# A change to a kernel

A Trainium2 kernel in raw Bass. Each change is traced through the code before it is run; then its result is given, and at the end why.

## The inputs

From the reference program:

~~~python
kernel_name = 'mk_adj_preln_d2_adj_r2_05ae72'
_drawn_inputs = setup_inputs
def setup_inputs(seed: int=0):
    np.random.seed(seed)
    _w = jnp.asarray
    def _rec_inputs():
        import jax
        import jax.numpy as jnp
        _gk = jax.random.key(seed)
        x = -0.0005207 + 1.001 * jax.random.normal(jax.random.fold_in(_gk, 1), (4096, 128), jnp.float32)
        _a = jax.random.bernoulli(jax.random.fold_in(_gk, 2), 0.00195312, (4096, 4096))
        _a = jnp.logical_or(_a, jnp.swapaxes(_a, -1, -2))
        _a = jnp.logical_or(_a, jnp.eye(4096, dtype=bool))
        _af = _a.astype(jnp.float32)
        _af = _af * jax.random.uniform(jax.random.fold_in(_gk, 3), (4096, 4096), jnp.float32, 0.05, 1)
        adj = _af
        return (x, adj)
    x, adj = _rec_inputs()
    def _L0_gnn_setup():
        import jax, jax.numpy as jnp
        import numpy as np
        N = 4096
        F_IN = 128
        F_OUT = 128
        key = jax.random.key(seed)
        k1, k2, k3, k4 = jax.random.split(key, 4)
        return {'input': jax.random.normal(k1, (N, F_IN), dtype=jnp.float32), 'adj': jax.random.uniform(k2, (N, N), dtype=jnp.float32), 'weight': jax.random.normal(k3, (F_IN, F_OUT), dtype=jnp.float32) * (1.0 / np.sqrt(F_OUT)), 'bias': jax.random.normal(k4, (F_OUT,), dtype=jnp.float32) * (1.0 / np.sqrt(F_OUT))}
    _L0_gnn_all = _L0_gnn_setup()
    _L0_gnn_in = {k: v for k, v in _L0_gnn_all.items() if k in ('weight', 'bias')}
    del _L0_gnn_all
    def _L1_gnn_setup():
        import jax, jax.numpy as jnp
        import numpy as np
        N = 4096
        D = 128
        CUTOFF = 1.0
        MU = 1.0
        SIGMA = 0.5
        def sensitivity(r, mu, sigma):
            return jnp.exp(-(1.0 / r - 1.0 / mu) ** 2 / (2.0 * sigma * sigma))
        key = jax.random.key(seed)
        k_z, k_d, k_w = jax.random.split(key, 3)
        z = jax.random.normal(k_z, (N, D), dtype=jnp.float32)
        dist_matrix = jax.random.uniform(k_d, (N, N), dtype=jnp.float32) * 2.0 + 0.05
        W = jax.random.normal(k_w, (D, D), dtype=jnp.float32)
        B = jnp.zeros((D,), dtype=jnp.float32)
        return {'z': z, 'dist_matrix': dist_matrix, 'W': W, 'B': B}
    _L1_gnn_all = _L1_gnn_setup()
    _L1_gnn_in = {k: v for k, v in _L1_gnn_all.items() if k in ('W', 'B')}
    del _L1_gnn_all
    return {'x': x, 'adj': adj, 'L0_gnn_weight': _L0_gnn_in['weight'], 'L0_gnn_bias': _L0_gnn_in['bias'], 'L1_gnn_W': _L1_gnn_in['W'], 'L1_gnn_B': _L1_gnn_in['B']}
def setup_inputs(seed=0):
    import zlib
    import numpy as np
    out = dict(_drawn_inputs(seed))
    spreads = {'L1_gnn_B': (0.0, 0.388)}
    factors = {}
    for name, (base, spread) in spreads.items():
        noise = np.random.default_rng([zlib.crc32(name.encode()), seed]).standard_normal(out[name].shape)
        drawn = base * np.exp(spread * noise) if base else spread * noise
        out[name] = jnp.asarray(drawn.astype(out[name].dtype))
    for name, factor in factors.items():
        out[name] = (out[name] * factor).astype(out[name].dtype)
    return out
~~~

## The kernel

This version passes the check below.

~~~python
import concourse.bass as bass
from concourse import mybir
from contextlib import ExitStack
P = 128
Q = 4
R = P // Q
N = 4096
D = 128
QCOLS = N // Q
KB = N // P
SUB = 4
SLAB = SUB * P
SLABS = N // SLAB
CHUNKS = 4
CCOLS = QCOLS // CHUNKS
KC = KB // CHUNKS
GROUPS = SLAB // R
ROW = GROUPS * CCOLS
PIECE = ROW // 2
PASSES = 3
MADE_IN = (((3, 1), (1, 1)), ((0, 1), (1, 0), (2, 1)), ((0, 0), (2, 0), (3, 0)))
BUFFERS = 3
KEPT = MADE_IN[0] + MADE_IN[1]
EPS = 1e-5
TINY = 2.0 ** -60
def graph_layers(nc, x, adj, w0, b0, w1, b1, out):
    f32 = mybir.dt.float32
    ALU, ACT, AX = mybir.AluOpType, mybir.ActivationFunctionType, mybir.AxisListType
    made = nc.dram_tensor("edge_weights", [SLABS, 1 + len(KEPT), P, PIECE], f32, kind="Internal").ap()
    made_at = {half: 1 + i for i, half in enumerate(KEPT)}
    cols_v = adj.rearrange("(s g r) (q c n) -> q g c r s n", g=SLABS, r=R, q=Q, c=CHUNKS)
    x_v = x.rearrange("(q t r) f -> q r t f", q=Q, r=R)
    out_v = out.rearrange("(q t g r) f -> q g r t f", q=Q, g=SLABS, t=SUB)
    ctx = ExitStack()
    with ctx:
        def sb(name, shape, dt=f32):
            return ctx.enter_context(nc.sbuf_tensor(name, shape, dt))
        def pb(name, shape):
            return ctx.enter_context(nc.psum_tensor(name, shape, f32))
        def sem(name):
            return ctx.enter_context(nc.semaphore(name))
        chunk = [sb(f"chunk{c}", [P, ROW]) for c in range(CHUNKS)]
        chunk_t = [sb(f"chunk_t{n}", [P, KC, SLAB]) for n in range(2)]
        odds = [sb(f"odds{n}", [P, PIECE]) for n in range(BUFFERS)]
        recip = [sb(f"recip{n}", [P, PIECE]) for n in range(BUFFERS)]
        tokens = sb("tokens", [P, KB, D])
        support = sb("support", [P, KB, D])
        message = sb("message", [P, KB, D])
        weight = [sb("weight0", [P, D]), sb("weight1", [P, D])]
        bias = [sb("bias0", [P, D]), sb("bias1", [P, D])]
        ident = sb("ident", [P, P])
        tiny = sb("tiny", [P, 1])
        fold = message[:, 0:Q, :]
        row_part = message[:, Q:2 * Q, :].rearrange("p c (g s) -> p c g s", g=SLABS)
        row_sum = message[:, 2 * Q, :]
        degree = sb("degree", [P, KB])
        dinv = sb("dinv", [P, KB])
        dtmp = sb("dtmp", [P, KB])
        dlog = sb("dlog", [P, KB])
        mean = sb("mean", [P, SUB])
        var = sb("var", [P, SUB])
        vlog = sb("vlog", [P, SUB])
        rstd = sb("rstd", [P, SUB])
        rtmp = sb("rtmp", [P, SUB])
        centred = sb("centred", [P, SUB, D])
        hidden = sb("hidden", [P, SUB, D])
        hidden_t = sb("hidden_t", [P, SLAB])
        acc_t = sb("acc_t", [P, SLAB])
        result = sb("result", [P, SUB, D])
        acc = pb("acc", [P, SLAB])
        hbank = pb("hbank", [P, SLAB])
        xbank = pb("xbank", [P, SUB, D])
        inputs_in = sem("inputs_in")
        loaded = [[sem(f"loaded{c}_{h}") for h in range(2)] for c in range(CHUNKS)]
        constants = sem("constants")
        summed = sem("summed")
        parts_added = sem("parts_added")
        folded = sem("folded")
        dve_step = sem("dve_step")
        var_ready = sem("var_ready")
        rstd_seed = sem("rstd_seed")
        small_log = sem("small_log")
        hidden_ready = sem("hidden_ready")
        hidden_turned = sem("hidden_turned")
        hidden_t_ready = sem("hidden_t_ready")
        projected = sem("projected")
        support_raw = sem("support_raw")
        degree_ready = sem("degree_ready")
        dinv_seed = sem("dinv_seed")
        support_ready = sem("support_ready")
        bias_added = sem("bias_added")
        turned = sem("turned")
        multiplied = sem("multiplied")
        acc_out = sem("acc_out")
        acc_turned = sem("acc_turned")
        x1_kept = sem("x1_kept")
        message_ready = sem("message_ready")
        masked = sem("masked")
        complemented = sem("complemented")
        squared = sem("squared")
        ln_done = sem("ln_done")
        inverted = sem("inverted")
        divided = [sem(f"divided{r}") for r in range(BUFFERS)]
        weighed = sem("weighed")
        spilled = [sem(f"spilled{r}") for r in range(BUFFERS)]
        result_ready = sem("result_ready")
        stored = sem("stored")
        block = ctx.enter_context(nc.Block())
        def pieces(t):
            return len(MADE_IN[t])
        def number(piece):
            t, g, r = piece
            return SLABS * sum(pieces(u) for u in range(t)) + pieces(t) * g + r
        def before(t, g, j, lag):
            g, r = g + (t == PASSES - 1) + (j - lag) // pieces(t), (j - lag) % pieces(t)
            if not isinstance(g, int) or 0 <= g < SLABS:
                return t, g, r
            if g >= SLABS or t == 1:
                return None
            return 1, SLABS + g, r
        def started(t, g, j):
            return before(t, g, j, 0)
        def uses(piece):
            t, g, r = piece
            return g + 1 + SLABS * sum(r < pieces(u) for u in range(t))
        def previous(piece):
            t, g, r = piece
            if not isinstance(g, int) or g > 0:
                return t, g - 1, r
            if t == 0 or r >= pieces(t - 1) and t == 1:
                return None
            return t - 1, SLABS - 1, r
        POOL_DIVIDES = ((1, 0), (1, 1), (1, 2), (0, 1), (2, 1))
        def wait_divided(eng, piece):
            eng.wait_ge(divided[piece[2]], uses(piece))
        def wait_spilled(eng, piece):
            eng.wait_ge(spilled[piece[2]], 16 * uses(piece))
        def divide(eng, piece):
            r = piece[2]
            eng.wait_ge(inverted, number(piece) + 1)
            eng.wait_ge(complemented, number(piece) + 1)
            eng.tensor_tensor(odds[r][:, :], odds[r][:, :], recip[r][:, :], ALU.mult).then_inc(divided[r], 1)
        def source(piece):
            c, h = MADE_IN[piece[0]][piece[2]]
            return chunk[c][:, h * PIECE:(h + 1) * PIECE]
        def wait(eng, s, value):
            if not isinstance(value, int) or value > 0:
                eng.wait_ge(s, value)
        def of_slab(t, g):
            tiles = t.rearrange("p (t g) ... -> p g t ...", g=SLABS)
            return tiles[:, g] if isinstance(g, int) else tiles[:, bass.ds(g, 1)].squeeze(1)
        def per_row(t):
            return t.unsqueeze(2).to_broadcast([P, SUB, D])
        def at(view, g, *rest):
            if isinstance(g, int):
                return view[(g,) + rest]
            return view[(bass.ds(g, 1),) + rest].squeeze(0)
        LOAD, KEPT_LOAD = Q * 16, 16
        def quarter(t, q):
            return t[q * R:(q + 1) * R]
        def load(t, g, c, h):
            half = chunk[c][:, h * PIECE:(h + 1) * PIECE]
            if t == PASSES - 1 and (c, h) in KEPT:
                i = KEPT.index((c, h))
                wait_spilled(nc.sync, (0, g, i) if i < pieces(0) else (1, g, i - pieces(0)))
                nc.sync.dma_start(half, at(made, g, made_at[c, h])).then_inc(loaded[c][h], 16)
                return
            for q in (2, 0, 3, 1):
                dst = quarter(half, q).rearrange("r (s n) -> r s n", n=CCOLS)
                nc.sync.dma_start(dst, at(cols_v[q], g, c, slice(None), slice(h * GROUPS // 2, (h + 1) * GROUPS // 2)))\
                  .then_inc(loaded[c][h], 16)
        def wait_loaded(eng, t, g, c, h):
            each = KEPT_LOAD if t == PASSES - 1 and (c, h) in KEPT else LOAD
            eng.wait_ge(loaded[c][h], LOAD * SLABS * t + each * (g + 1))
        SUM_ORDER = (0, 3, 1, 2)
        def slot_summed(eng, g, c):
            eng.wait_ge(summed, CHUNKS * g + SUM_ORDER.index(c) + 1)
        def slot_turned(eng, t, g, c):
            eng.wait_ge(turned, CHUNKS * ((t - 1) * SLABS + g) + c + 1)
        def slot_masked(eng, piece):
            eng.wait_ge(masked, number(piece) + 1)
        @block.sync
        def _(sp):
            def load_inputs():
                for q in range(Q):
                    sp.dma_start(quarter(tokens, q), x_v[q]).then_inc(inputs_in, 16)
                sp.dma_start(weight[0][:, :], w0).then_inc(inputs_in, 16)
                sp.dma_start(weight[1][:, :], w1).then_inc(inputs_in, 16)
                for n, b in enumerate((b0, b1)):
                    sp.dma_start(bias[n][:, :], b.rearrange("(o f) -> o f", o=1).to_broadcast([P, D]))\
                      .then_inc(inputs_in, 16)
            for n, c in enumerate(SUM_ORDER):
                load(0, 0, c, 0)
                load(0, 0, c, 1)
                if n == 0:
                    load_inputs()
            def after_sums(g, t, to):
                slot_summed(sp, g, 0)
                load(t, to, 0, 0)
                load(t, to, 0, 1)
                slot_masked(sp, (0, g, 0))
                load(t, to, 3, 0)
                load(t, to, 3, 1)
                slot_masked(sp, (0, g, 1))
                load(t, to, 1, 0)
                load(t, to, 1, 1)
                slot_summed(sp, g, 2)
                load(t, to, 2, 0)
                load(t, to, 2, 1)
            def after_first(g, t, to):
                for c in range(CHUNKS):
                    slot_turned(sp, 1, g, c)
                    if c == 3:
                        load(t, to, c, 0)
                        load(t, to, c, 1)
                    else:
                        made_h = MADE_IN[1][c][1]
                        load(t, to, c, 1 - made_h)
                        slot_masked(sp, (1, g, c))
                        load(t, to, c, made_h)
            def store(g):
                sp.wait_ge(result_ready, g + 1)
                for q in range(Q):
                    sp.dma_start(at(out_v[q], g), quarter(result, q)).then_inc(stored, 16)
            def after_second(g):
                inside = not isinstance(g, int)
                for r, c in enumerate((0, 2, 3)):
                    if inside or 0 <= g < SLABS - 1:
                        slot_turned(sp, 2, g, c)
                        load(2, g + 1, c, 1)
                    if inside or g < SLABS - 2:
                        slot_masked(sp, (2, g + 1, r))
                        load(2, g + 2, c, 0)
                    if r == 0 and (inside or 0 <= g < SLABS - 1):
                        slot_turned(sp, 2, g, 1)
                        load(2, g + 1, 1, 0)
                        load(2, g + 1, 1, 1)
            with sp.Fori(0, SLABS - 1) as g:
                after_sums(g, 0, g + 1)
            after_sums(SLABS - 1, 1, 0)
            with sp.Fori(0, SLABS - 1) as g:
                after_first(g, 1, g + 1)
            after_first(SLABS - 1, 2, 0)
            after_second(-1)
            after_second(0)
            with sp.Fori(1, SLABS - 2) as g:
                after_second(g)
                store(g - 1)
            after_second(SLABS - 2)
            for g in range(SLABS - 3, SLABS):
                store(g)
            sp.wait_ge(stored, Q * 16 * SLABS)
        @block.gpsimd
        def _(pool):
            pool.memset(tiny[:, :], TINY).then_inc(constants, 1)
            pool.memset(ident[:, :], 0.0).then_inc(constants, 1)
            pool.wait_ge(constants, 2)
            pool.affine_select(out=ident[:, :], in_=ident[:, :], compare_op=ALU.not_equal, fill=1.0, base=0,
                               pattern=[[-1, P]], channel_multiplier=1).then_inc(constants, 1)
            pool.memset(fold[:, :, :], 0.0).then_inc(constants, 1)
            pool.wait_ge(constants, 4)
            for q in range(Q):
                pool.affine_select(out=fold[:, 0, 0:R], in_=fold[:, 0, 0:R], compare_op=ALU.not_equal, fill=1.0,
                                   base=-q * R, pattern=[[-1, R]], channel_multiplier=1).then_inc(constants, 1)
                pool.wait_ge(constants, 5 + q)
            for o in range(1, Q):
                pool.tensor_copy(fold[:, o, o * R:(o + 1) * R], fold[:, 0, 0:R]).then_inc(constants, 1)
            def square(piece):
                a = odds[piece[2]][:, :]
                pool.wait_ge(masked, number(piece) + 1)
                if previous(piece):
                    wait_divided(pool, previous(piece))
                pool.tensor_tensor(recip[piece[2]][:, :], a, a, ALU.mult).then_inc(squared, 1)
            def beat(turn, g, j):
                piece, last = started(turn, g, j), before(turn, g, j, 1)
                if piece:
                    square(piece)
                if last and (last[0], last[2]) in POOL_DIVIDES:
                    divide(pool, last)
            def beats(turn, g):
                for j in range(pieces(turn)):
                    beat(turn, g, j)
            def pass1(g):
                for j in range(pieces(0)):
                    square((0, g, j))
                for j in range(pieces(0)):
                    if (0, j) in POOL_DIVIDES:
                        divide(pool, (0, g, j))
            pass1(0)
            with pool.Fori(1, SLABS) as g:
                pass1(g)
            pool.wait_ge(inputs_in, 8 * 16)
            pool.wait_ge(hidden_ready, SLABS)
            pool.tensor_tensor(tokens[:, :, :], tokens[:, :, :],
                               bias[0][:, :].unsqueeze(1).to_broadcast([P, KB, D]), ALU.add).then_inc(bias_added, 1)
            beats(1, 0)
            with pool.Fori(1, SLABS) as g:
                beats(1, g)
            beats(2, -1)
            with pool.Fori(0, SLABS - 1) as g:
                beats(2, g)
            beats(2, SLABS - 1)
        @block.tensor
        def _(pe):
            def turn_hidden(n):
                pe.wait_ge(hidden_ready, n + 1)
                wait(pe, hidden_t_ready, n)
                for s in range(SUB):
                    last = pe.transpose(hbank[:, bass.ts(s, P)], hidden[:, s, :], ident[:, :])
                last.then_inc(hidden_turned, 1)
            def project(n, w):
                pe.wait_ge(hidden_t_ready, n + 1)
                for s in range(SUB):
                    last = pe.matmul(xbank[:, s, :], hidden_t[:, bass.ts(s, P)], weight[w][:, :], start=True, stop=True)
                last.then_inc(projected, 1)
            def turn_acc(n):
                pe.wait_ge(acc_out, n + 1)
                for s in range(SUB):
                    last = pe.transpose(xbank[:, s, :], acc_t[:, bass.ts(s, P)], ident[:, :])
                last.then_inc(acc_turned, 1)
            def multiply(turn, g, k):
                c, kc = divmod(k, KC)
                if k == 0:
                    wait(pe, acc_out, turn * SLABS + g)
                    pe.wait_ge((support_ready, message_ready)[turn], SLABS)
                if kc == 0:
                    pe.wait_ge(turned, CHUNKS * (turn * SLABS + g) + c + 1)
                pe.matmul(acc[:, :], (support, message)[turn][:, k, :], chunk_t[c % 2][:, kc, :], start=k == 0,
                          stop=k == KB - 1).then_inc(multiplied, 1)
            def slab(turn, g, finish):
                n = turn * SLABS + g
                for k in range(KB):
                    if finish == "message" and k == 3 * KC:
                        project(SLABS + n - 1, 1)
                    multiply(turn, g, k)
                    if finish and k == 0:
                        if finish == "message":
                            pe.wait_ge(support_raw, SLABS)
                            wait(pe, message_ready, n - 1)
                        else:
                            pe.wait_ge(message_ready, SLABS)
                            wait(pe, result_ready, n - SLABS - 1)
                        turn_acc(n - 1)
                    if finish == "message" and k == 2 * KC + 2:
                        turn_hidden(SLABS + n - 1)
            pe.wait_ge(constants, 8 + Q - 1)
            pe.wait_ge(inputs_in, 8 * 16)
            turn_hidden(0)
            project(0, 0)
            with pe.Fori(1, SLABS) as g:
                turn_hidden(g)
                pe.wait_ge(support_raw, g)
                project(g, 0)
            pe.wait_ge(parts_added, 1)
            for o in range(Q):
                last = pe.matmul(acc[:, 0:KB], fold[:, o, :], row_sum.rearrange("p (g o t) -> p o t g", o=Q, t=SUB)[:, o],
                                 start=o == 0, stop=o == Q - 1)
            last.then_inc(folded, 1)
            slab(0, 0, None)
            with pe.Fori(1, SLABS) as g:
                slab(0, g, "message")
            pe.wait_ge(message_ready, SLABS - 1)
            turn_acc(SLABS - 1)
            turn_hidden(2 * SLABS - 1)
            project(2 * SLABS - 1, 1)
            slab(1, 0, None)
            with pe.Fori(1, SLABS) as g:
                slab(1, g, "result")
            pe.wait_ge(result_ready, SLABS - 1)
            turn_acc(2 * SLABS - 1)
        @block.scalar
        def _(act):
            def norm_seed(n, step):
                act.wait_ge(var_ready, n + 1)
                act.activation(vlog[:, :], var[:, :], ACT.Ln).then_inc(small_log, 1)
                act.wait_ge(small_log, step + 1)
                act.activation(rstd[:, :], vlog[:, :], ACT.Exp, scale=-0.5).then_inc(rstd_seed, 1)
            def relu_hidden(n):
                act.wait_ge(hidden_turned, n + 1)
                wait(act, projected, n)
                act.activation(hidden_t[:, :], hbank[:, :], ACT.Relu).then_inc(hidden_t_ready, 1)
            def copy_acc(n):
                act.wait_ge(multiplied, KB * (n + 1))
                wait(act, acc_turned, n)
                act.activation(acc_t[:, :], acc[:, :], ACT.Copy).then_inc(acc_out, 1)
            def copy_support(g):
                act.wait_ge(projected, g + 1)
                act.activation(of_slab(support, g), xbank[:, :, :], ACT.Copy).then_inc(support_raw, 1)
            act.preload_act_table_set("natural_log_exp_and_others")
            def complement(piece):
                t = odds[piece[2]]
                act.wait_ge(squared, number(piece) + 1)
                act.activation(t[:, :], t[:, :], ACT.Square, bias=1.0, scale=-1.0).then_inc(complemented, 1)
            def log(piece):
                t = recip[piece[2]]
                act.wait_ge(squared, number(piece) + 1)
                act.activation(t[:, :], t[:, :], ACT.Ln, bias=tiny[:, :]).then_inc(ln_done, 1)
            def invert(piece):
                t = recip[piece[2]]
                act.wait_ge(ln_done, number(piece) + 1)
                act.activation(t[:, :], t[:, :], ACT.Exp, scale=-1.0).then_inc(inverted, 1)
            def gaussian(piece):
                t = odds[piece[2]]
                wait_divided(act, piece)
                act.activation(t[:, :], t[:, :], ACT.Exp, scale=-2.0).then_inc(weighed, 1)
            def spill(piece):
                turn, g, r = piece
                act.wait_ge(weighed, number(piece) + 1)
                act.dma_start(at(made, g, made_at[MADE_IN[turn][r]]), odds[r][:, :]).then_inc(spilled[r], 16)
            def beat(t, g, j, after={}, gaussian_first=False):
                p1, p2, p3 = (before(t, g, j, lag) for lag in (1, 2, 3))
                if p3 and p3[0] < 2:
                    spill(p3)
                steps = ((log, p1), (invert, p1), (complement, p1), (gaussian, p2))
                for step, piece in (steps[3:] + steps[:3] if gaussian_first else steps):
                    if piece:
                        step(piece)
                    if step in after:
                        after[step]()
            def pass1(g):
                first, second = (0, g, 0), (0, g, 1)
                norm_seed(g, g)
                log(first)
                invert(first)
                complement(first)
                log(second)
                invert(second)
                complement(second)
                gaussian(first)
                relu_hidden(g)
                spill(first)
                gaussian(second)
                copy_support(g)
                spill(second)
            with act.Fori(0, SLABS) as g:
                pass1(g)
            act.wait_ge(degree_ready, 1)
            act.activation(dlog[:, :], degree[:, :], ACT.Ln).then_inc(small_log, 1)
            act.wait_ge(small_log, SLABS + 1)
            act.activation(dinv[:, :], dlog[:, :], ACT.Exp, scale=-0.5).then_inc(dinv_seed, 1)
            def slab(t, g, done):
                last_message = isinstance(g, int) and g < 0
                n = SLABS - 1 if last_message else (t - 1) * SLABS + g - 1
                after = {j: {} for j in range(pieces(t))}
                if "sum" in done:
                    after[0][log if t == 2 and not last_message else complement] = lambda: copy_acc(n)
                if "norm" in done:
                    after[1][complement] = lambda: norm_seed(SLABS + n, SLABS + n + 1)
                    after[1 if last_message else 2][gaussian if last_message else complement] = lambda: relu_hidden(SLABS + n)
                for j in range(pieces(t)):
                    beat(t, g, j, after[j], t == 2 and j == 2)
            slab(1, 0, ())
            with act.Fori(1, SLABS) as g:
                slab(1, g, ("sum", "norm"))
            slab(2, -1, ("sum", "norm"))
            slab(2, 0, ())
            with act.Fori(1, SLABS - 1) as g:
                slab(2, g, ("sum",))
            slab(2, SLABS - 1, ("sum",))
            copy_acc(2 * SLABS - 1)
        @block.vector
        def _(dve):
            NORM_STEPS = 9
            MIX_STEPS = 3
            DEGREE_STEPS = 4
            PASS2 = NORM_STEPS * SLABS + DEGREE_STEPS
            def link(base, j, ins):
                ins.then_inc(dve_step, 1)
                dve.wait_ge(dve_step, base + j)
            def norm_var(base, n, rows):
                link(base, 1, dve.reduce_sum(mean[:, :], rows, axis=AX.X))
                link(base, 2, dve.tensor_scalar(mean[:, :], mean[:, :], 1.0 / D, None, ALU.mult))
                link(base, 3, dve.tensor_tensor(centred[:, :, :], rows, per_row(mean[:, :]), ALU.subtract))
                wait(dve, hidden_turned, n)
                link(base, 4, dve.tensor_tensor(hidden[:, :, :], centred[:, :, :], centred[:, :, :], ALU.mult))
                link(base, 5, dve.reduce_sum(var[:, :], hidden[:, :, :], axis=AX.X))
                dve.tensor_scalar(var[:, :], var[:, :], 1.0 / D, EPS, ALU.mult, ALU.add).then_inc(var_ready, 1)
            def norm_out(base, n):
                dve.wait_ge(rstd_seed, n + 1)
                link(base, 6, dve.tensor_tensor(rtmp[:, :], rstd[:, :], rstd[:, :], ALU.mult))
                link(base, 7, dve.tensor_tensor(rtmp[:, :], rtmp[:, :], var[:, :], ALU.mult))
                link(base, 8, dve.tensor_scalar(rtmp[:, :], rtmp[:, :], -0.5, 1.5, ALU.mult, ALU.add))
                link(base, 9, dve.tensor_tensor(rstd[:, :], rstd[:, :], rtmp[:, :], ALU.mult))
                dve.tensor_tensor(hidden[:, :, :], centred[:, :, :], per_row(rstd[:, :]), ALU.mult)\
                   .then_inc(hidden_ready, 1)
            def row_sums(g, c):
                wait_loaded(dve, 0, g, c, 0)
                wait_loaded(dve, 0, g, c, 1)
                out = row_part[:, c, g] if isinstance(g, int) else row_part[:, c, bass.ds(g, 1)].squeeze(1)
                dve.reduce_sum(out, chunk[c][:, :].rearrange("p (s n) -> p s n", s=GROUPS), axis=AX.X).then_inc(summed, 1)
            def turn_chunk(t, g, c):
                n = CHUNKS * ((t - 1) * SLABS + g) + c
                wait(dve, multiplied, KC * (n - 1))
                for h in range(2):
                    if t == 2 and (c, h) in MADE_IN[2]:
                        piece = (2, g, MADE_IN[2].index((c, h)))
                        dve.wait_ge(weighed, number(piece) + 1)
                        src = odds[piece[2]]
                    else:
                        wait_loaded(dve, t, g, c, h)
                        src = chunk[c][:, h * PIECE:(h + 1) * PIECE]
                    for o in range(2):
                        dst = chunk_t[c % 2][:, :, :].rearrange("p k (t o r) -> p o t k r", t=SUB, o=Q)[:, 2 * h + o]
                        last = dve.transpose(dst, src[:, o * (PIECE // 2):(o + 1) * (PIECE // 2)]
                                             .rearrange("p (t k r) -> p t k r", t=SUB, k=KC))
                last.then_inc(turned, 1)
            def mask(piece):
                t, g, r = piece
                c, h = MADE_IN[t][r]
                if t == 0:
                    slot_summed(dve, g, c)
                elif t == 1:
                    slot_turned(dve, 1, g, c)
                else:
                    wait_loaded(dve, 2, g, c, h)
                last = previous(piece)
                if last and last[0] < 2:
                    wait_spilled(dve, last)
                elif last:
                    slot_turned(dve, 2, last[1], MADE_IN[2][r][0])
                a = source(piece)
                dve.scalar_tensor_tensor(odds[r][:, :], a, 1.0, a, ALU.is_lt, ALU.mult).then_inc(masked, 1)
            def mix(n):
                base = PASS2 + (MIX_STEPS + NORM_STEPS) * n
                dve.wait_ge(acc_turned, n + 1)
                link(base, 1, dve.tensor_tensor(centred[:, :, :], xbank[:, :, :], of_slab(support, n), ALU.add))
                link(base, 2, dve.tensor_tensor(centred[:, :, :], centred[:, :, :], per_row(of_slab(dinv, n)), ALU.mult))
                link(base, 3, dve.tensor_tensor(result[:, :, :], of_slab(tokens, n), centred[:, :, :], ALU.add))
                norm_var(base + MIX_STEPS, SLABS + n, result[:, :, :])
                dve.tensor_copy(of_slab(tokens, n), result[:, :, :]).then_inc(x1_kept, 1)
            def give_message(n):
                dve.wait_ge(projected, SLABS + n + 1)
                dve.tensor_tensor(of_slab(message, n), xbank[:, :, :],
                                  bias[1][:, :].unsqueeze(1).to_broadcast([P, SUB, D]), ALU.add)\
                   .then_inc(message_ready, 1)
            def give_result(n):
                dve.wait_ge(acc_turned, SLABS + n + 1)
                wait(dve, stored, Q * 16 * n)
                dve.tensor_tensor(result[:, :, :], xbank[:, :, :], of_slab(tokens, n), ALU.add)\
                   .then_inc(result_ready, 1)
            def end_beat(turn, g, j):
                last = before(turn, g, j, 1)
                if last and (last[0], last[2]) not in POOL_DIVIDES:
                    divide(dve, last)
            def pass1(g):
                base = NORM_STEPS * g
                row_sums(g, 0)
                if isinstance(g, int):
                    dve.wait_ge(inputs_in, 8 * 16)
                norm_var(base, g, of_slab(tokens, g))
                row_sums(g, 3)
                mask((0, g, 0))
                row_sums(g, 1)
                mask((0, g, 1))
                row_sums(g, 2)
                norm_out(base, g)
                for j in range(pieces(0)):
                    if (0, j) not in POOL_DIVIDES:
                        divide(dve, (0, g, j))
            pass1(0)
            with dve.Fori(1, SLABS) as g:
                pass1(g)
            base = NORM_STEPS * SLABS
            dve.wait_ge(summed, CHUNKS * SLABS)
            dve.reduce_sum(row_sum, row_part.rearrange("p c g s -> p (g s) c"), axis=AX.X).then_inc(parts_added, 1)
            turn_chunk(1, 0, 0)
            dve.wait_ge(folded, 1)
            dve.tensor_scalar(degree[:, :], acc[:, 0:KB], 1.0, None, ALU.add).then_inc(degree_ready, 1)
            turn_chunk(1, 0, 1)
            mask((1, 0, 0))
            dve.wait_ge(dinv_seed, 1)
            link(base, 1, dve.tensor_tensor(dtmp[:, :], dinv[:, :], dinv[:, :], ALU.mult))
            link(base, 2, dve.tensor_tensor(dtmp[:, :], dtmp[:, :], degree[:, :], ALU.mult))
            link(base, 3, dve.tensor_scalar(dtmp[:, :], dtmp[:, :], -0.5, 1.5, ALU.mult, ALU.add))
            link(base, 4, dve.tensor_tensor(dinv[:, :], dinv[:, :], dtmp[:, :], ALU.mult))
            dve.wait_ge(support_raw, SLABS)
            for g in range(SLABS):
                dve.tensor_tensor(of_slab(support, g), of_slab(support, g), per_row(of_slab(dinv, g)), ALU.mult)\
                   .then_inc(support_ready, 1)
            dve.wait_ge(support_ready, SLABS)
            end_beat(1, 0, 0)
            def slab1(g, from_beat=0):
                if from_beat == 0:
                    turn_chunk(1, g, 0)
                    mask((1, g, 0))
                    if not (isinstance(g, int) and g < 2):
                        give_message(g - 2)
                    turn_chunk(1, g, 1)
                    mix(g - 1)
                    end_beat(1, g, 0)
                mask((1, g, 1))
                turn_chunk(1, g, 2)
                if from_beat == 0:
                    norm_out(PASS2 + (MIX_STEPS + NORM_STEPS) * (g - 1) + MIX_STEPS, SLABS + g - 1)
                end_beat(1, g, 1)
                mask((1, g, 2))
                turn_chunk(1, g, 3)
                end_beat(1, g, 2)
            slab1(0, from_beat=1)
            dve.wait_ge(bias_added, 1)
            slab1(1)
            with dve.Fori(2, SLABS) as g:
                slab1(g)
            base = PASS2 + (MIX_STEPS + NORM_STEPS) * (SLABS - 1) + MIX_STEPS
            mask((2, 0, 0))
            give_message(SLABS - 2)
            mix(SLABS - 1)
            end_beat(2, -1, 0)
            norm_out(base, 2 * SLABS - 1)
            mask((2, 0, 1))
            end_beat(2, -1, 1)
            give_message(SLABS - 1)
            mask((2, 0, 2))
            turn_chunk(2, 0, 0)
            end_beat(2, -1, 2)
            def slab2(g):
                for j in range(pieces(2)):
                    if j > 0 or not (isinstance(g, int) and g == 0):
                        turn_chunk(2, g, j if j == 0 else j + 1)
                    if started(2, g, j):
                        mask(started(2, g, j))
                    if j == 0:
                        turn_chunk(2, g, 1)
                    if j == 1 and not (isinstance(g, int) and g == 0):
                        give_result(g - 1)
                    end_beat(2, g, j)
            slab2(0)
            dve.wait_ge(x1_kept, SLABS)
            with dve.Fori(1, SLABS - 1) as g:
                slab2(g)
            slab2(SLABS - 1)
            give_result(SLABS - 1)
_INS = ['x', 'adj', 'L0_gnn_weight', 'L0_gnn_bias', 'L1_gnn_W', 'L1_gnn_B']
_OUTS = [((N, D), 'float32')]
def kernel(**inputs):
    import numpy as _np
    import concourse.bacc as _bacc
    from concourse import mybir as _mybir
    from concourse.bass_utils import run_bass_kernel_spmd as _run
    nc = _bacc.Bacc("TRN2", target_bir_lowering=False, num_devices=1)
    arrays, args = {}, []
    for name in _INS:
        a = _np.ascontiguousarray(inputs[name])
        arrays[f"in_{name}_dram"] = a
        args.append(nc.dram_tensor(f"in_{name}_dram", a.shape, _mybir.dt.from_np(a.dtype), kind="ExternalInput").ap())
    for i, (shape, dtype) in enumerate(_OUTS):
        dt = _mybir.dt.from_np(_np.dtype(dtype))
        args.append(nc.dram_tensor(f"out_{i}_dram", shape, dt, kind="ExternalOutput").ap())
    graph_layers(nc, *args)
    r = _run(nc, [arrays], core_ids=[0])
    return r.results[0]["out_0_dram"]
~~~

## The check

Each version is built for the chip and then run in the instruction-level simulator with its race detector on. The run must end, and the outputs must be finite and agree with the reference within bounds. A version can fail by a data race, a semaphore race, a deadlock, NaN or inf, wrong values, a read of memory that it has not written, or a refusal by the build. The simulator fills memory that was never written with NaN and refuses most reads of bytes that still belong to an earlier tile.

## Change 1, to the kernel above

~~~diff
--- before.py
+++ after.py
@@ -448,7 +448,7 @@
                     after[1][complement] = lambda: norm_seed(SLABS + n, SLABS + n + 1)
                     after[1 if last_message else 2][gaussian if last_message else complement] = lambda: relu_hidden(SLABS + n)
                 for j in range(pieces(t)):
-                    beat(t, g, j, after[j], t == 2 and j == 2)
+                    beat(t, g, j, after[j], t == 2)
             slab(1, 0, ())
             with act.Fori(1, SLABS) as g:
                 slab(1, g, ("sum", "norm"))
~~~

### Trace

1. The diff has one hunk. In ScalarE's `slab(t, g, done)`, the last argument of `beat` changes from `t == 2 and j == 2` to `t == 2`. `gaussian_first` becomes true for j = 0 and j = 1 of every pass-3 slab: `slab(2, -1)`, `slab(2, 0)`, the loop and `slab(2, 7)`. It touches the order on ScalarE's queue of `gaussian`, `log`, `invert`, `complement`, and of the hooks tied to them (`copy_acc`, `norm_seed`, `relu_hidden`). buffers concerned are odds, recip, acc, acc_t, hbank, hidden_t, var, vlog and rstd. No shape or semaphore count changes.

2. Order inside a changed beat. `steps[3:] + steps[:3]` gives gaussian(p2), log(p1), invert(p1), complement(p1). A hook runs straight after its step through `if step in after: after[step]()`, whether or not the piece exists. Hooks therefore move with their steps.

3. Slabs 1,0 to 1,7 are unaffected, since t is 1. Counts when they end: norm_seed ran for 0..7 in pass 1 and for 8..14 in `slab(1, 1..7)`, so rstd_seed is 15. relu_hidden ran for the same 15 indices, so hidden_t_ready is 15.

4. `slab(2, -1)`, j = 0. Here last_message is true, n = 7 and done is ("sum", "norm"). The hook in after[0] is keyed on complement: copy_acc(7). p3 = (1,7,0) is spilled first. p2: g = -1+1+(-2)//3 = -1, r = 1, which `before` maps to (1,7,1). Does gaussian((1,7,1)) stall? It waits on divided[1], and GpSimd's `divide` of (1,7,1) in its beat (1,7,2) needs inverted and complemented of that piece. Both were issued at ScalarE's `slab(1, 7)` j = 2. Satisfied. Then come log, invert and complement of (1,7,2), and copy_acc(7), which waits multiplied >= 256. PE's `slab(0, 7, "message")` supplies that. This beat passes.

5. `slab(2, -1)`, j = 1. The hooks are after[1][complement] = norm_seed(15) and, because last_message is true, after[1][gaussian] = relu_hidden(15). Old order: log, invert, complement, norm_seed(15), gaussian, relu_hidden(15). New order: gaussian, relu_hidden(15), log, invert, complement, norm_seed(15). The two hooks have swapped.
p2 is (1,7,2). GpSimd divides it in `beats(2, -1)` j = 0 after square((2,0,0)). That square needs mask((2,0,0)), whose wait on the spill of (1,7,0) is met by step 4. So gaussian itself goes through, and relu_hidden(15) comes next.

6. Can relu_hidden(15) be released without norm_seed(15)? It executes `act.wait_ge(hidden_turned, n + 1)`, so it needs 16. PE increments hidden_turned once per turn_hidden: indices 0..7, then 8..14 inside the message slabs (`turn_hidden(SLABS + n - 1)`, n = 1..7), then `turn_hidden(2 * SLABS - 1)`. The sixteenth is that last call, which waits hidden_ready >= 16.
hidden_ready is raised only by norm_out: 8 in pass 1, 7 in `slab1(1..7)`, and the sixteenth in `norm_out(base, 2 * SLABS - 1)`. That call begins with `dve.wait_ge(rstd_seed, n + 1)`, again 16.
rstd_seed is raised only in norm_seed and stands at 15. Its sixteenth increment comes from norm_seed(15), which ScalarE would issue only after relu_hidden(15). The Trainium skill gives ScalarE a strict FIFO queue, and the wait sits ahead in this engine's own program. The cycle is ACT relu_hidden(15) → PE turn_hidden(15) → DVE norm_out(15) → ACT norm_seed(15).

7. Does any other increment break the cycle? turn_hidden, norm_out and norm_seed are the sole producers of hidden_turned, hidden_ready and rstd_seed. Their totals are exactly 16 each, so there is no surplus. The loop is closed on every schedule.

8. The remaining slabs, briefly. In `slab(2, g)` for g from 0, j = 0 would run gaussian((2,g,1)) before log((2,g,2)). The divide of (2,g,1) depends on the previous beat's invert and complement, and (2,1) belongs to GpSimd. At j = 1, gaussian((2,g,2)) waits on the DVE `end_beat(2, g, 0)`, whose inputs ScalarE issued at j = 0. DVE reaches it after `turn_chunk(2, g, 0)` and `turn_chunk(2, g, 1)`; the latter waits multiplied, hence copy_acc of the previous slab, which hangs on log at j = 0 and precedes this gaussian. No new cycle appears there, and none of it is reached anyway.

9. Weighing. Before the stuck beat, only gaussian((1,7,1)) and gaussian((1,7,2)) move, both still behind their divided waits, so no earlier race stands out. The certain fault is the four-link cycle at j = 1 of `slab(2, -1)`. The forecast is that ScalarE, PE and VectorE stop for ever there.

Verdict before the run: it deadlocks (chance of passing: 2 in 100).

### Result

The version deadlocked.

~~~text
DeadlockException: Deadlock detected!
simulate(): machine quiescent with 10 timeline(s) still parked — deadlock:
  Core 0: ACT waits for PE, PE waits for DVE, DVE waits for ACT.
  The program has branches, so an instruction said to be still to come may never run.
  Core 0: ACT is stuck at I-1400 (EventSemaphore, just before kernel.py:381): hidden_turned (Sem118) is 15 and must be >= 16. PE I-1100 (Matmult, kernel.py:309) would add 1, but comes 4 instructions after I-1096, where PE is stuck.
  Core 0: PE is stuck at I-1096 (EventSemaphore, just before kernel.py:309): hidden_ready (Sem117) is 15 and must be >= 16. DVE I-1994 (TensorTensor, kernel.py:484) would add 1, but comes 4 instructions after I-1986, where DVE is stuck.
  Core 0: DVE is stuck at I-1986 (TensorTensor, kernel.py:480): rstd_seed (Sem115) is 15 and must be >= 16. ACT I-1411 (Activation, kernel.py:377) would add 1, but comes 6 instructions after I-1400, where ACT is stuck.
  Core 0: PL is stuck at I-892 (EventSemaphore, just before kernel.py:273): masked (Sem132) is 41 and must be >= 42. DVE I-1997 (TensorScalarPtr, kernel.py:522) would add 1, but comes 6 instructions after I-1986, where DVE is stuck; 7 more instructions 
~~~

## Trying a fix

Steps 5 and 6 found this cycle. ACT's hidden_turned 15 is relu_hidden(15), PE's hidden_ready 15 is turn_hidden(15), and DVE's rstd_seed 15 is norm_out(15). A repair must issue norm_seed(15) first; hooking relu_hidden(15) to beat 2's gaussian does so and keeps gaussian first everywhere.

~~~diff
--- before.py
+++ after.py
@@ -447,5 +447,5 @@
                 if "norm" in done:
                     after[1][complement] = lambda: norm_seed(SLABS + n, SLABS + n + 1)
-                    after[1 if last_message else 2][gaussian if last_message else complement] = lambda: relu_hidden(SLABS + n)
+                    after[2][gaussian if last_message else complement] = lambda: relu_hidden(SLABS + n)
                 for j in range(pieces(t)):
                     beat(t, g, j, after[j], t == 2)
~~~

norm_seed(15) now ends beat 1, so norm_out(15) and turn_hidden(15) can run. The new risk is gaussian((2,0,0)) ahead of relu_hidden(15). Its divide is VectorE's end_beat(2, -1, 1), which precedes give_message(7), the wait that needs relu_hidden(15), so no cycle returns. Later beats find their divides fed by earlier beats; all counts stay equal. A race hidden behind the deadlock is the small remaining doubt. Chance of passing: 93 in 100.

The patched version passed the check.

The run confirms that the ring is gone and that gaussian first passes in all three beats of every pass-3 slab; the patched version was not run on a chip. The patch cures the fault and keeps the whole change. It adds an order: `relu_hidden(15)` now follows `gaussian((2, 0, 0))`, which waits for VectorE's `end_beat(2, -1, 1)`. By the code, calling it straight after `norm_seed(15)` in the `complement` hook would also break the cycle; that was not run.

## Why change 1 failed

The deciding rule comes from the code: on its own engine, a wait must not precede the increment that it indirectly needs. Before the change, beat 1 of `slab(2, -1)` ran `complement` and its hook `norm_seed(15)` ahead of `gaussian` and its hook. A chip would hang too, since the Trainium skill's page "Debugging Trainium Hangs" names an unsatisfiable set of semaphore waits as a cause of hangs.

The trace in hindsight. Steps 5 and 6 decided it.
Step 8 is false in "the latter waits multiplied, hence copy_acc of the previous slab". `turn_chunk(2, g, 1)` waits for 32(8 + g) multiplies, all of which can finish before `copy_acc(8 + g - 1)`; they need only `copy_acc(8 + g - 2)`.
Step 9 is false in "Before the stuck beat, only gaussian((1,7,1)) and gaussian((1,7,2)) move": the second belongs to the stuck beat itself.
The patched version ran gaussian first at j = 0 and j = 1 of every pass-3 slab and passed, which bears out step 8's "No new cycle appears there".

To carry over. When a flag reorders steps that carry hooks, write out the new order of the hooks in each special-case call, here `last_message`, and follow each moved wait through the other engines to see whether its producer needs an increment now issued after it.
